# A change to a kernel

A Trainium2 kernel in raw Bass. Each change is traced through the code before it is run; then its result is given, and at the end why.

## The inputs

From the reference program:

~~~python
kernel_name = 'mk_flamingo_gated_d1_seqx_r4_e6a9f2'
~~~

The reference program's inputs, by name, type and shape:

~~~text
x: float32 [4, 512, 256]
ctx_1024: float32 [4, 1024, 256]
g_xattn: float32 [1]
g_ffn: float32 [1]
L0_xattn_cos: float32 [1024, 32]
L0_xattn_sin: float32 [1024, 32]
L0_xattn_ln_lat_g: float32 [256]
L0_xattn_ln_lat_b: float32 [256]
L0_xattn_ln_ctx_g: float32 [256]
L0_xattn_ln_ctx_b: float32 [256]
L0_xattn_Wq: float32 [256, 1024]
L0_xattn_Wkv: float32 [256, 2048]
L0_xattn_Wo: float32 [1024, 256]
L0_xattn_bo: float32 [256]
L0_ffn_w1: float32 [4, 256, 1024]
L0_ffn_b1: float32 [4, 1024]
L0_ffn_w2: float32 [4, 1024, 256]
L0_ffn_b2: float32 [4, 256]
L0_ffn_wr: float32 [256, 4]
L0_ffn_br: float32 [4]
~~~

## The kernel

This version passes the check below. Parts that the changes do not touch are left out, as marked.

~~~python
from contextlib import ExitStack
import concourse.bass as bass
from concourse import mybir
ALU = mybir.AluOpType
ACT = mybir.ActivationFunctionType
F32 = mybir.dt.float32
F32R = mybir.dt.float32r
EPS = 1e-5
CLIP = 11.0
EXP_LOW, EXP_HIGH = 1.6701700790245659e-05, 59874.14171519782
def flamingo_kernel(nc, x, ctx_in, g_xattn, g_ffn, cos, sin, lat_g, lat_b, ctx_g, ctx_b, w_q, w_kv, w_o, b_o,
                    w_1, b_1, w_2, b_2, w_r, b_r, out):
    P = 128
    B, N, D = x.shape
# ... lines 15 to 17 left out
    DH = 2 * HALF
    E, _, HID = w_1.shape
    KT = D // P
    UNITS = INNER // (4 * DH)
    UW = 4 * DH
    ST = S // P
    NT = N // P
# ... lines 25 to 27 left out
    PAIRS = 2 * UNITS
    MT = HID // P
    EARLY = (B - 1) * NT
    TS = 256
    SLOT_TILES = (2 * EARLY * P) // TS + E - 1
    JOBS = SLOT_TILES + E
    assert (P, KT, ST, NT, STEPS, DH, N) == (128, 2, 8, 4, ST, 64, 512)
    with ExitStack() as stack:
# ... lines 36 to 55 left out
        gb_sp = sb("gb_sp", [2, E * MT], F32R)
# ... lines 57 to 62 left out
        xacc = sb("xacc", [B * NT, D])
# ... lines 64 to 81 left out
        index = sb("index", [16])
# ... lines 83 to 85 left out
        route = sb("route", [2, EARLY], mybir.dt.int32)
        owner = sb("owner", [16], mybir.dt.int32)
        gate2 = sb("gate2", [2, EARLY])
        b1k = sb("b1k", [SLOT_TILES * MT])
        gbk = sb("gbk", [SLOT_TILES * MT])
# ... lines 91 to 101 left out
        b1t = sb("b1t", [E * MT])
        gb = sb("gb", [E * MT])
# ... lines 104 to 107 left out
        fgate = gates2[:, 3:4]
        f_logit = f_gates[:, 0:64].rearrange("p (t e) -> p t e", e=E)
        f_tmp = f_gates[:, 64:128].rearrange("p (t e) -> p t e", e=E)
        f_rank = f_gates[:, 128:192].rearrange("p (t e) -> p t e", e=E)
        f_gate = f_gates[:, 192:256].rearrange("p (t e) -> p t e", e=E)
        f_max = f_gates[:, 256:272]
        f_sum = f_gates[:, 272:288]
        f_inv = f_gates[:, 288:304]
# ... lines 116 to 120 left out
        csum = recip[:, 0:D]
        f_rows = lat_r[:]
        b2b = acc[:, 0, :].rearrange("p (e d) -> p e d", e=E)
# ... lines 124 to 175 left out
        l_tr = sem("l_tr")
# ... lines 177 to 205 left out
        o_ready = sem("o_ready")
# ... lines 207 to 230 left out
        ld_b2 = sem("ld_b2")
# ... lines 232 to 242 left out
        f_lout = sem("f_lout")
        f_chain = sem("f_chain")
        f_diff = sem("f_diff")
        f_exp = sem("f_exp")
# ... lines 247 to 259 left out
        y_out = sem("y_out")
        cs_mm = sem("cs_mm")
        cs_chain = sem("cs_chain")
        fin = sem("fin")
        stored = sem("stored")
# ... lines 265 to 270 left out
        def pair_no(b, p):
            return b * PAIRS + p
        QH = N // 2
# ... lines 274 to 280 left out
        def k_part(u, t, part):
            return kst[:, u % 2, :, part, t * P:(t + 1) * P]
        HALVES = 2 * B
        EH = EARLY // 2
        R_NORM, R_TURN = STEPS + 1, STEPS + 2
        R_RANK = R_TURN + EH + 1
        LATE_TILE = 4
# ... lines 288 to 291 left out
        def piece_of(piece, part):
            at = (piece // 2) * 4096 + part * 2048 + (piece % 2) * 1024
            return big[0][:, at:at + 1024]
# ... lines 295 to 307 left out
        def w_of(job, half, part):
            at = half * 4096 + part * 2048
            return big[job % 2][:, at:at + 2048]
        def attention(eng, before, step):
# ... lines 312 to 314 left out
            with eng.Fori(0, B - 1) as b:
# ... lines 316 to 318 left out
            for u in range(1, UNITS):
                for s in range(STEPS):
                    step(B - 1, u, s, True)
# ... lines 322 to 326 left out
        def next_pair(b, p):
            return (b, p + 1) if p + 1 < PAIRS else (b + 1, 0)
        block = stack.enter_context(nc.Block())
        @block.sync
        def _(sp):
            def bcast(v):
                return v.rearrange("(a n) -> a n", a=1).to_broadcast([P, v.shape[0]])
# ... lines 334 to 342 left out
            def load_wo(b, u, last):
# ... lines 344 to 347 left out
                for g in range(4):
                    half, h = g // 2, g % 2
                    at = h * DH + half * 32
                    sp.dma_start(w_raw[g * 32:(g + 1) * 32], w_o[u * UW:(u + 1) * UW, :].rearrange("(q p) n -> p q n", p=P)
                                 [at:at + 32]).then_inc(ld_wo, 16)
# ... lines 353 to 356 left out
            def before():
# ... lines 358 to 364 left out
                sp.dma_start(xacc[:, 0:NT, :], x[0].rearrange("(a p) d -> p a d", p=P)).then_inc(ld_x[0], 16)
# ... lines 366 to 378 left out
                for t in range(1, B):
                    sp.dma_start(xacc[:, t * NT:(t + 1) * NT, :], x[t].rearrange("(a p) d -> p a d", p=P)).then_inc(ld_x[1], 16)
            def step(b, u, s, last):
# ... lines 382 to 390 left out
                if last and i == STEPS:
                    sp.wait_ge(zeroed, 1)
                    sp.dma_start(xs_d[:].rearrange("(t p) d -> p t d", p=P),
                                 zeros.unsqueeze(1).to_broadcast([P, SLOT_TILES * TS // P, D])).then_inc(slots_clear, 16)
                if last and u == UNITS - 1:
# ... lines 396 to 398 left out
                    for piece, at in enumerate((1, 1, 4, 5)):
                        if s == at:
# ... lines 401 to 405 left out
            def load_piece(piece, e):
                sp.wait_ge(pv_done, (B - 1) * BS + BS - STEPS)
# ... lines 408 to 417 left out
            def load_weights(job):
# ... lines 419 to 425 left out
                for half in range(2):
                    if job == 1 and half == 0:
                        sp.wait_ge(p_ready, PIECES)
                    elif job < 3:
                        sp.wait_ge(den_ready if job == 2 else pv_done, B * (PAIRS if job == 2 else BS))
# ... lines 431 to 436 left out
                sp.dma_start(ys_d[k * TS:(k + 1) * TS, :].rearrange("(i p) d -> p i d", p=P),
                             y_st[:, k % 2, :].rearrange("p (i d) -> p i d", i=2)).then_inc(y_stored[k % 2], 16)
            attention(sp, before, step)
            load_weights(1)
            load_weights(2)
            sp.wait_ge(den_ready, B * PAIRS)
            sp.dma_start(b2b, b_2.rearrange("(a e) n -> a e n", a=1).to_broadcast([P, E, D])).then_inc(ld_b2, 16)
            for k in range(SLOT_TILES):
                if k:
                    store_slots(k - 1)
                    load_weights(k + 2)
                if k + 2 < SLOT_TILES:
                    load_slots(k + 2)
# ... lines 450 to 459 stand in the diff
            def ctx_scale(b, t):
                pool.wait_ge(c_ag, tile_no(b, t) + 1)
                g.tensor_tensor(c_rs[:, t % 4, 0:1], c_mv[:, t % 4, 1:2], eps[:, 0:1], ALU.add).then_inc(c_e1, 1)
                pool.wait_ge(c_e1, tile_no(b, t) + 1)
                g.tensor_tensor(c_rs[:, t % 4, 1:2], c_rs[:, t % 4, 0:1], mhalf[:, 0:1], ALU.pow).then_inc(c_rstd, 1)
            def lat_scale(b):
                pool.wait_ge(l_ag, b * NT + NT)
                v = l_mv[:, :, 1]
                e1, r, w, e2 = (l_rs[:, i, :] for i in range(4))
                n = [b * 6]
                def chain(ins):
                    n[0] = n[0] + 1
                    ins.then_inc(l_ch, 1)
                    pool.wait_ge(l_ch, n[0])
                chain(g.tensor_tensor(e1, v, eps[:, 0:NT], ALU.add))
                chain(g.tensor_tensor(r, e1, mhalf[:, 0:NT], ALU.pow))
                chain(g.tensor_tensor(w, r, r, ALU.mult))
                chain(g.tensor_tensor(w, w, v, ALU.mult))
                chain(g.tensor_tensor(w, w, eps[:, 0:NT], ALU.add))
                chain(g.tensor_tensor(e2, w, mhalf[:, 0:NT], ALU.pow))
                g.tensor_tensor(e1, e2, r, ALU.mult).then_inc(l_scale, 1)
            def wq_low(b, u):
                pool.wait_ge(wq_high, b * UNITS + u + 1)
                g.tensor_tensor(wq[:, 1], w_raw[:], wq[:, 0].bitcast(F32), ALU.subtract).then_inc(wq_ready, 1)
            def wo_low(b, u):
                pool.wait_ge(wo_high, b * UNITS + u + 1)
                g.tensor_tensor(wo[:, 1], w_raw[:], wo[:, 0].bitcast(F32), ALU.subtract).then_inc(wo_ready, 1)
            def rotate(b, u, t):
# ... lines 488 to 490 left out
                g.tensor_tensor(rot_s[:].rearrange("p (h a c) -> p h a c", h=4, a=2), kh[:, :, ::-1, :],
                                sinb[:, t].unsqueeze(1).to_broadcast([P, 4, 2, HALF]), ALU.mult).then_inc(rot2, 1)
                pool.wait_ge(rot1, n + 1)
                pool.wait_ge(rot2, n + 1)
                g.tensor_tensor(k_rot[:], rot_c[:], rot_s[:], ALU.add).then_inc(rot, 1)
            def rows_scale(lo, hi):
                pool.wait_ge(f_kept, hi // NT)
                n = hi - lo
                g.tensor_tensor(f_rs[:, 0, lo:hi], f_mv[:, lo:hi, 1], eps[:, 0:1].to_broadcast([P, n]), ALU.add).then_inc(f_eps, 1)
                pool.wait_ge(f_eps, 1 if lo == 0 else 2)
                g.tensor_tensor(f_rs[:, 1, lo:hi], f_rs[:, 0, lo:hi], mhalf[:, 0:1].to_broadcast([P, n]),
                                ALU.pow).then_inc(f_rstd, 1)
            def piece_low(piece):
                pool.wait_ge(p_high, piece + 1)
                g.tensor_tensor(piece_of(piece, 1), piece_raw(piece), piece_of(piece, 0).bitcast(F32),
                                ALU.subtract).then_inc(p_ready, 1)
            def scatter(n):
                j, r = (n // 2 + 4) % EARLY, n % 2
                if n == 0:
                    pool.wait_ge(r_routed, 1)
                    pool.wait_ge(slots_clear, 16)
                    pool.wait_ge(f_norm, EARLY)
                if n == 16:
                    pool.wait_ge(f_again, 4)
                g.indirect_dma_start(xs_d[:], bass.IndirectOffsetOnAxis(ap=route[:, r, j:j + 1], axis=0),
                                     x_row(j) if n < 16 else more[:, j, :], None,
                                     bounds_check=SLOT_TILES * TS - 1, oob_is_err=False).then_inc(scattered[n // 8], 16)
            def gather(n):
                if n == 0:
                    pool.wait_ge(y_stored[0], 16 * ((SLOT_TILES + 1) // 2))
                    pool.wait_ge(y_stored[1], 16 * (SLOT_TILES // 2))
                    pool.wait_ge(h_mm, SLOT_TILES * MT)
                j, r = n // 2, n % 2
                g.indirect_dma_start(y_row(n), None, ys_d[:],
                                     bass.IndirectOffsetOnAxis(ap=route[:, r, j:j + 1], axis=0),
                                     bounds_check=SLOT_TILES * TS - 1, oob_is_err=False).then_inc(gathered[n // 6], 16)
            def w_low(job, chunk):
                half, c = chunk // 4, chunk % 4
                cols = slice(c * 512, (c + 1) * 512)
                pool.wait_ge(w_high[half], (job - 1) * 4 + c + 1)
                low = g.tensor_tensor(w_of(job, half, 1)[:, cols], raw_of(job, half)[:, cols],
                                      w_of(job, half, 0)[:, cols].bitcast(F32), ALU.subtract)
                if c == 3:
                    low.then_inc(w_ready[half], 1)
            def before():
# ... lines 536 to 544 left out
                g.iota(index[:], pattern=[[1, 16]], base=0, channel_multiplier=0,
                       allow_small_or_imprecise_dtypes=True).then_inc(const2, 1)
                g.iota(spans[:], pattern=[[TS, 6]], base=0, channel_multiplier=0,
                       allow_small_or_imprecise_dtypes=True).then_inc(const2, 1)
                for t in range(SLOTS):
                    if t < ST:
                        ctx_scale(0, t)
                    if t == 3:
                        pool.wait_ge(const, 6)
                    if 0 <= t - 3 < ST:
                        rotate(0, 0, t - 3)
                    if t == 3:
                        lat_scale(0)
                    if t == 5:
                        wq_low(0, 0)
# ... lines 560 to 565 stand in the diff
                    wq_low(*next_unit(b, u))
                if s == 7:
                    wo_low(b, u)
                if not last and 0 <= i - SCALE < ST:
                    ctx_scale(b + 1, i - SCALE)
                if not last and i == L_NORM - 1:
                    lat_scale(b + 1)
                if last and i == STEPS:
# ... lines 574 to 587 stand in the diff
            attention(pool, before, step)
            for job in range(1, JOBS):
                for chunk in range(2 * 4):
# ... lines 591 to 599 stand in the diff
            def bcast(v):
                return v.rearrange("(a n) -> a n", a=1).to_broadcast([P, v.shape[0]])
            def k_split(b, u, t):
                act.wait_ge(k_tr, kv_no(b, u, t) + 1)
                a.activation(k_part(u, t, 0), tr[:, 0:UW].rearrange("p (j s) -> p j s", j=2), ACT.Copy).then_inc(k_out, 1)
            def kv_evac(b, u, t):
                act.wait_ge(kv_ready, kv_no(b, u, t) + 1)
                wait(act, rot, kv_no(b, u, t))
                a.activation(k_raw[:], kv[:, 0:UW], ACT.Copy).then_inc(kraw_out, 1)
                a.activation(val[:, u % 2, t, :], kv[:, UW:2 * UW], ACT.Copy).then_inc(kv_out, 1)
            def ctx_affine(b, t, bank, high=True):
                act.wait_ge(c_tr, tile_no(b, t) + 1)
                wait(act, c_ready, tile_no(b, t))
                for dst in ((ctx_t[:, 0, :, t * P:(t + 1) * P], c_aff) if high else (c_aff,)):
# ... lines 614 to 617 left out
            def lat_affine(b, hf, bank):
                act.wait_ge(l_tr, b * 2 + hf + 1)
# ... lines 620 to 648 left out
            def x_out(hf):
# ... lines 650 to 652 left out
                if hf >= EH:
                    if hf == EH:
                        act.wait_ge(wo_mm, B * UNITS * 2)
# ... lines 656 to 660 left out
            def w_round(job, chunk):
                half, c = chunk // 4, chunk % 4
                cols = slice(c * 512, (c + 1) * 512)
                if c == 0:
                    act.wait_ge(f_ldw[job % 2][half], 16 * ((job + 1) // 2))
                    if job > 1:
                        act.wait_ge((h_mm, y_mm)[half], (job - 1) * MT)
# ... lines 668 to 693 left out
            def step(b, u, s, last):
# ... lines 695 to 705 left out
                if c == 1 and not (is_first(b, u) and s == 1):
                    o_round(*((b, p - 1) if p else (b - 1, PAIRS - 1)))
# ... lines 708 to 718 left out
                if c == 1 and not (last and p == PAIRS - 1):
# ... lines 720 to 722 left out
                if last and i == R_RANK + 1:
                    act.wait_ge(f_diff, 1)
                    a.activation(f_tmp[:, 0:EARLY, :], f_logit[:, 0:EARLY, :], ACT.Exp).then_inc(f_exp, 1)
# ... lines 726 to 730 left out
            def gelu(n):
                job, m = n // MT, n % MT
# ... lines 733 to 735 left out
                at = n if routed else n - SLOT_TILES * MT
                bias = (b1k if routed else b1t)[:, at:at + 1]
                a.activation(h, h, ACT.Gelu, bias=bias).then_inc(h_act, 1)
            a.activation(gb[:], b1t[:], ACT.Gelu).then_inc(gb_done, 1)
            act.wait_ge(r_biased, 1)
            a.activation(gbk[:], b1k[:], ACT.Gelu).then_inc(gbk_done, 1)
            for n in range(JOBS * MT):
                job, m = n // MT, n % MT
                gelu(n)
                if job + 1 < JOBS:
                    w_round(job + 1, m)
                if n == 1:
                    o_round(B - 1, PAIRS - 1)
                if job + 1 < SLOT_TILES and m == 3:
# ... lines 750 to 756 stand in the diff
        def _(dve):
            v = nc.vector
            def ctx_stats(b, t):
                dve.wait_ge(ld_ctx[t % 4], b * (16 * ST // 4) + 16 * (t // 4 + 1))
                v.bn_stats(c_bn[:, t % 4, :], rows[:, t % 4, :]).then_inc(c_st, 1)
            def ctx_aggregate(b, t):
                v.bn_aggr(c_mv[:, t % 4, :], c_bn[:, t % 4, :]).then_inc(c_ag, 1)
            def ctx_norm(b, t):
                dve.wait_ge(c_rstd, tile_no(b, t) + 1)
                v.tensor_scalar(rows[:, t % 4, :], rows[:, t % 4, :], c_mv[:, t % 4, 0:1], c_rs[:, t % 4, 1:2],
                                ALU.subtract, ALU.mult).then_inc(c_norm, 1)
            def ctx_low(b, t):
                dve.wait_ge(c_affd, tile_no(b, t) + 1)
                v.tensor_tensor(ctx_t[:, 1, :, t * P:(t + 1) * P], c_aff[:], ctx_t[:, 0, :, t * P:(t + 1) * P].bitcast(F32),
                                ALU.subtract).then_inc(c_ready, 1)
            def ctx_split(t):
# ... lines 773 to 775 left out
                v.tensor_tensor(ctx_t[:, 1, :, t * P:(t + 1) * P], c_aff[:], ctx_t[:, 0, :, t * P:(t + 1) * P].bitcast(F32),
                                ALU.subtract).then_inc(c_ready, 1)
            def k_low(b, u, t):
                dve.wait_ge(k_out, kv_no(b, u, t) + 1)
                v.tensor_tensor(k_part(u, t, 1), tr[:, 0:UW].rearrange("p (j s) -> p j s", j=2),
                                k_part(u, t, 0).bitcast(F32), ALU.subtract).then_inc(k_ready, 1)
            def lat_stats(b, t):
                first = isinstance(b, int) and b == 0
                dve.wait_ge(ld_x[0 if first else 1], 16 if first else 16 * (B - 1))
                row = xacc[:, t, :] if isinstance(b, int) else xacc[:, bass.ds(b * NT + t, 1), :].rearrange("p a d -> p (a d)")
# ... lines 786 to 788 left out
            def lat_norm(b, t):
                dve.wait_ge(l_scale, b + 1)
                row = xacc[:, t, :] if isinstance(b, int) else xacc[:, bass.ds(b * NT + t, 1), :].rearrange("p a d -> p (a d)")
                v.tensor_scalar(lat_r[:, t, :], row, l_mv[:, t, 0:1], l_rs[:, 0, t:t + 1],
                                ALU.subtract, ALU.mult).then_inc(l_norm, 1)
            def lat_low(b, hf):
                dve.wait_ge(l_affd, b * 2 + hf + 1)
                sl = slice(hf * QH, (hf + 1) * QH)
                v.tensor_tensor(lat_t[:, 1, :, sl], l_aff[:], lat_t[:, 0, :, sl].bitcast(F32),
                                ALU.subtract).then_inc(l_ready, 1)
            def wkv_low(u):
                dve.wait_ge(wkv_h, u + 1)
                for w in range(2):
                    cols = slice(w * INNER + u * UW, w * INNER + (u + 1) * UW)
                    last = v.tensor_tensor(wkv[:, 1, :, cols], wkv_raw[:, u, :, w, :], wkv[:, 0, :, cols].bitcast(F32),
                                           ALU.subtract)
                last.then_inc(wkv_ready, 1)
            def rot_cos(b, u, t):
                wait(dve, k_tr, kv_no(b, u, t))
                dve.wait_ge(kv_out, kv_no(b, u, t) + 1)
                v.tensor_tensor(rot_c[:].rearrange("p (h c) -> p h c", h=8), kv[:, 0:UW].rearrange("p (h c) -> p h c", h=8),
                                cosb[:, t].unsqueeze(1).to_broadcast([P, 8, HALF]),
                                ALU.mult).then_inc(rot1, 1)
            def q_low(b, p):
                dve.wait_ge(q_high, pair_no(b, p) + 1)
                v.tensor_tensor(q_sp[:, p % 2, 1, :], mi[:], q_sp[:, p % 2, 0, :].bitcast(F32), ALU.subtract).then_inc(q_ready, 1)
# ... lines 815 to 818 left out
            def sums(b, u, s, i):
# ... lines 820 to 823 left out
                if c == 1:
                    wait(dve, den_ready, q)
                    v.tensor_tensor(acc[:, i, :], prob[:, 0, i, :], prob[:, 1, i, :], ALU.add).then_inc(summed[i], 1)
                else:
                    dve.wait_ge(summed[i], q * 3 + c - 1)
                    v.tensor_tensor(acc[:, i, :], acc[:, i, :], prob[:, s % 2, i, :], ALU.add).then_inc(summed[i], 1)
            def reciprocals(b, p):
# ... lines 831 to 834 left out
                for to in range(2):
                    for half in range(2):
                        last = v.reciprocal(rc[to * DH:(to + 1) * DH, half * 8:(half + 1) * 8],
# ... lines 838 to 840 left out
                v.transpose(recip[:], rc[:].unsqueeze(2).to_broadcast([P, N // 32, 32])).then_inc(rec_done, 1)
            def normalise(b, p):
                dve.wait_ge(pv_done, (pair_no(b, p) + 1) * CH)
                dve.wait_ge(rec_done, pair_no(b, p) + 1)
                v.tensor_tensor(recip[:], pv[:], recip[:], ALU.mult).then_inc(o_norm, 1)
            def o_low(b, p):
                dve.wait_ge(o_high, pair_no(b, p) + 1)
                v.tensor_tensor(o_sp[:, 1, p % 2, :], recip[:], o_sp[:, 0, p % 2, :].bitcast(F32),
                                ALU.subtract).then_inc(o_ready, 1)
            def residual(b, u, hf):
                dve.wait_ge(wo_mm, (b * UNITS + u) * 2 + hf + 1)
                if isinstance(b, int):
                    dst = xacc[:, b * NT + 2 * hf:b * NT + 2 * hf + 2, :]
                else:
                    dst = xacc[:, bass.ds(b * NT + 2 * hf, 2), :]
                v.scalar_tensor_tensor(dst, mi[:].rearrange("p (a d) -> p a d", a=2), tgate, dst,
                                       ALU.mult, ALU.add).then_inc(wo_out, 1)
            def before():
                for t in range(SLOTS):
# ... lines 860 to 869 left out
                    if t == 2:
                        dve.wait_ge(ld_rope, 16 * 2)
                        v.tensor_scalar(sinb[:, :, 0, :], sinb[:, :, 1, :], -1.0, None, ALU.mult).then_inc(const, 1)
# ... lines 873 to 890 left out
            def step(b, u, s, last):
# ... lines 892 to 895 left out
                last_pair = (b, p - 1) if p else (b - 1, PAIRS - 1)
                has_last = not (is_first(b, u) and s < CH)
                if c == 2 and not (last and p == PAIRS - 1):
# ... lines 899 to 931 left out
                if last and i == R_RANK + 2:
# ... lines 933 to 966 left out
                if last and i == R_RANK:
                    rank_gates(0, EARLY)
                if last and i == R_RANK + 2:
                    last_gates(0, EARLY)
                    route_done()
                if last and i == R_RANK + 3:
                    route_owners()
                if last and i == R_RANK + 4:
                    route_biases()
                if last and i == R_RANK + 7:
# ... lines 977 to 981 left out
            def rows_bias(j, first):
                if first == 0:
                    dve.wait_ge(ld_bo, 16)
                row = row_at(xacc, j)
                v.scalar_tensor_tensor(row, bo_b[:], tgate, row, ALU.mult, ALU.add).then_inc(f_bias, 1)
            def rows_stats(j, t):
                v.bn_stats(f_bn[:, t, :], row_at(xacc, j)).then_inc(f_stat, 1)
# ... lines 989 to 994 left out
            def rows_norm(hf):
                dve.wait_ge(f_rstd, 1 if hf < EH else 2)
                if hf == 0:
                    dve.wait_ge(c_tr, B * ST)
                if hf == EH + 1:
                    dve.wait_ge(f_tr, EH + 1)
                for i in range(2):
# ... lines 1002 to 1005 left out
                    v.tensor_scalar(dst, xacc[:, j, :], f_mv[:, j, 0:1], f_rs[:, 1, j:j + 1],
                                    ALU.subtract, ALU.mult).then_inc(f_norm, 1)
            def rows_again():
                dve.wait_ge(scattered[0], 16 * 8)
                for j in range(4):
                    v.tensor_scalar(more[:, j, :], xacc[:, j, :], f_mv[:, j, 0:1], f_rs[:, 1, j:j + 1],
                                    ALU.subtract, ALU.mult).then_inc(f_again, 1)
            def logits(hf, src):
                dve.wait_ge(f_lmm, hf + 1)
                v.tensor_tensor(f_logit[:, 2 * hf:2 * hf + 2, :], src.rearrange("p (t e) -> p t e", e=E),
                                brb[:].unsqueeze(1).to_broadcast([P, 2, E]), ALU.add).then_inc(f_lout, 1)
            n_chain = [0]
            def chain(ins):
# ... lines 1019 to 1032 stand in the diff
                            ins = v.tensor_tensor(to[:, :, e0:e1], lg[:, :, j:j + 1].to_broadcast([P, R, e1 - e0]),
                                                  lg[:, :, e0:e1], op)
                    chain(ins)
                    if j:
# ... lines 1037 to 1052 stand in the diff
                before_me = tr[:, UW:UW + EARLY * E].rearrange("p (t e) -> p t e", e=E)
                totals = tr[:, UW + EARLY * E:UW + 2 * EARLY * E].rearrange("p (t e) -> p e t", e=E)
                chain(v.tensor_reduce(r_num, totals, mybir.AxisListType.X, ALU.add))
                chain(v.tensor_tensor(r_over, r_num.unsqueeze(2).to_broadcast([P, E, 6]),
                                      spans[:].unsqueeze(1).to_broadcast([P, E, 6]), ALU.is_gt))
                chain(v.tensor_reduce(r_tiles, r_over, mybir.AxisListType.X, ALU.add))
                chain(v.tensor_scalar(r_base[:, 0:1], r_tiles[:, 0:1], 0.0, None, ALU.mult))
                for e in range(1, E):
                    chain(v.tensor_tensor(r_base[:, e:e + 1], r_base[:, e - 1:e], r_tiles[:, e - 1:e], ALU.add))
                v.scalar_tensor_tensor(r_pos, r_base.unsqueeze(1).to_broadcast([P, EARLY, E]), float(TS), before_me,
                                       ALU.mult, ALU.add).then_inc(r_read, 1)
            def route_done():
                dve.wait_ge(r_read, 1)
                rank, gate = f_rank[:, 0:EARLY, :], f_gate[:, 0:EARLY, :]
                v.scalar_tensor_tensor(r_sel[:, 0], rank, 0.0, r_pos, ALU.is_equal, ALU.mult)
                chain(v.scalar_tensor_tensor(r_sel[:, 1], rank, 1.0, r_pos, ALU.is_equal, ALU.mult))
                chain(v.tensor_reduce(r_slot, r_sel, mybir.AxisListType.X, ALU.add))
                v.tensor_copy(route[:], r_slot).then_inc(r_routed, 1)
                v.scalar_tensor_tensor(r_sel[:, 0], rank, 0.0, gate, ALU.is_equal, ALU.mult)
                chain(v.scalar_tensor_tensor(r_sel[:, 1], rank, 1.0, gate, ALU.is_equal, ALU.mult))
                chain(v.tensor_reduce(gate2[:], r_sel, mybir.AxisListType.X, ALU.add))
            def route_owners():
                chain(v.tensor_tensor(r_after, index[:, 0:SLOT_TILES].unsqueeze(2).to_broadcast([P, SLOT_TILES, E - 1]),
                                      r_base[:, 1:E].unsqueeze(1).to_broadcast([P, SLOT_TILES, E - 1]), ALU.is_ge))
                chain(v.tensor_reduce(r_owner, r_after, mybir.AxisListType.X, ALU.add))
                v.tensor_copy(owner[:, 0:SLOT_TILES], r_owner).then_inc(r_owned, 1)
            def route_biases():
                b1e = b1t[:].rearrange("p (e m) -> p e m", e=E)
                for e in range(E):
                    ins = v.scalar_tensor_tensor(r_bias[:, e], r_owner.unsqueeze(2).to_broadcast([P, SLOT_TILES, MT]), float(e),
                                                 b1e[:, e].unsqueeze(1).to_broadcast([P, SLOT_TILES, MT]),
                                                 ALU.is_equal, ALU.mult)
                chain(ins)
                v.tensor_reduce(b1k[:].rearrange("p (k m) -> p k m", m=MT), r_bias.rearrange("p e k m -> p k m e"),
                                mybir.AxisListType.X, ALU.add).then_inc(r_biased, 1)
            def slots_low(k):
                dve.wait_ge(s_high, k + 1)
                v.tensor_tensor(x_k[:, k % 2, 1], tr[:].rearrange("p (k n) -> p k n", k=KT), x_k[:, k % 2, 0].bitcast(F32),
                                ALU.subtract).then_inc(s_ready, 1)
            attention(dve, before, step)
            def x_low(hf):
                dve.wait_ge(f_raw, hf + 1)
# ... lines 1095 to 1105 stand in the diff
                v.tensor_copy(gb_sp[:, 0, :], gb[:]).then_inc(gbh, 1)
                dve.wait_ge(gbh, 1)
                v.tensor_tensor(gb_sp[:, 1, :], gb[:], gb_sp[:, 0, :].bitcast(F32), ALU.subtract).then_inc(gb_ready, 1)
            def biases(e):
                dve.wait_ge(cs_mm, e + 1)
                ins = v.tensor_tensor(csum, yb[(e + 1) % 2][0][:, 0:D], csum, ALU.add)
                ins.then_inc(cs_out, 1)
                dve.wait_ge(cs_out, e + 1)
                if e == E - 1:
                    chain(v.tensor_scalar(csum, csum, fgate, None, ALU.mult))
            def hidden(n):
                dve.wait_ge(h_act, n + 1)
                wait(dve, y_mm, n - 3)
                routed = n // MT < SLOT_TILES
                w = TS if routed else N
                at = n if routed else n - SLOT_TILES * MT
                c = (gbk if routed else gb)[:, at:at + 1]
                src, dst = hb[n % 4][:, 0:w], hid_sp[:, n % 4]
                v.tensor_scalar(dst[:, 0, 0:w], src, c, None, ALU.subtract).then_inc(h_high, 1)
                dve.wait_ge(h_high, n + 1)
                v.scalar_tensor_tensor(dst[:, 1, 0:w], src, c, dst[:, 0, 0:w].bitcast(F32),
                                       ALU.subtract, ALU.subtract).then_inc(h_ready, 1)
            def copy_slots(k):
                dve.wait_ge(y_mm, (k + 1) * MT)
                wait(dve, y_stored[k % 2], 16 * (k // 2))
# ... lines 1131 to 1136 stand in the diff
                                           ALU.mult, ALU.add).then_inc(y_out, 1)
            def collect(j):
                if j % 3 == 0:
                    dve.wait_ge(gathered[j // 3], 16 * 6)
                for r in range(2):
                    row = xacc[:, j, :]
                    v.scalar_tensor_tensor(row, y_row(2 * j + r), gate2[:, r, j:j + 1], row, ALU.mult, ALU.add).then_inc(y_took, 1)
# ... lines 1144 to 1152 stand in the diff
                hidden(n)
                if n == 0:
                    reciprocals(B - 1, PAIRS - 1)
                    normalise(B - 1, PAIRS - 1)
                if n == 2:
                    o_low(B - 1, PAIRS - 1)
                if n in (7, 10):
                    residual(B - 1, UNITS - 1, (n - 7) // 3)
                if job + 1 < SLOT_TILES and m == 3:
                    slots_low(job + 1)
                if m == 2 and 1 <= job <= SLOT_TILES:
                    copy_slots(job - 1)
                if job == 1 and m >= 4:
                    dve.wait_ge(wo_out, B * UNITS * 2)
                    rows_stats(EARLY + m - 4, m - 4)
                    dve.wait_ge(f_stat, EARLY + m - 3)
                    rows_aggregate(m - 4)
                    if m == MT - 1:
                        rows_keep(B - 1)
                if job in (LATE_TILE - 1, LATE_TILE) and m == 5:
                    rows_norm(EH + job - LATE_TILE + 1)
                if job in (LATE_TILE, LATE_TILE + 1) and m == 6:
# ... lines 1175 to 1201 stand in the diff
            def three(dst, lhs, rhs, start, stop, **kw):
                mm(dst, lhs(0), rhs(0), start=start, stop=False, **kw)
                mm(dst, lhs(0), rhs(1), start=False, stop=False, **kw)
                return mm(dst, lhs(1), rhs(0), start=False, stop=stop, **kw)
            def ctx_turn(b, t, bank):
                pe.wait_ge(c_norm, tile_no(b, t) + 1)
                for k in range(KT):
                    last = nc.tensor.transpose(bank[:, k * P:(k + 1) * P], rows[:, t % 4, k * P:(k + 1) * P], ident[:])
                last.then_inc(c_tr, 1)
            def lat_turn(b, hf, bank):
                pe.wait_ge(l_norm, b * NT + 2 * hf + 2)
                for i in range(2):
                    for k in range(KT):
                        last = nc.tensor.transpose(bank[:, k * QH + i * P:k * QH + (i + 1) * P],
                                                   lat_r[:, 2 * hf + i, k * P:(k + 1) * P], ident[:])
                last.then_inc(l_tr, 1)
# ... lines 1218 to 1251 left out
            def values(b, u, s):
# ... lines 1253 to 1255 left out
                for i in range(2):
                    pe.wait_ge(clamped[i], step_no(b, u, s) + 1)
                    for g in range(4):
                        half, h = g // 2, g % 2
                        at = (2 * j + h) * DH + half * 32
                        last = mm(pv[g * 32:(g + 1) * 32, :], val[:, u % 2, 2 * c + i, at:at + 32],
                                  prob[:, s % 2, i, h * N:(h + 1) * N], start=c == 0 and i == 0, stop=c == CH - 1 and i == 1)
                last.then_inc(pv_done, 1)
            def denominators(b, p):
                for i in range(2):
                    pe.wait_ge(summed[i], (pair_no(b, p) + 1) * 3)
                    for g in range(4):
                        half, h = g // 2, g % 2
                        at = h * N + half * QH
                        last = mm(mi[g * 32:(g + 1) * 32, 0:QH], ones[:, 0:32], acc[:, i, at:at + QH],
                                  start=i == 0, stop=i == 1)
                last.then_inc(den_ready, 1)
            def project(b, u, hf):
                pe.wait_ge(o_ready, pair_no(b, 2 * u + 1) + 1)
# ... lines 1275 to 1296 left out
            def count_slots():
                pe.wait_ge(r_masked, 1)
                pe.wait_ge(const2, 3)
                at = UW + EARLY * E
                mm(tr[:, UW:at], tri[:], r_mask, start=True, stop=False)
                for t in range(EARLY - 1):
                    left = EARLY - 1 - t
                    mm(tr[:, UW + (t + 1) * E:at].rearrange("p (t e) -> p t e", e=E), ones[:],
                       r_mask[:, t:t + 1, :].to_broadcast([P, left, E]), start=False, stop=t == EARLY - 2)
                mm(tr[:, at:at + EARLY * E], ones[:], r_mask, start=True, stop=True).then_inc(r_count, 1)
            def router(hf, bank, at):
                pe.wait_ge(f_raw, hf + 1)
                for i in range(2):
                    for k in range(KT):
                        last = mm(bank[:, (at + i) * E:(at + i + 1) * E], xt_raw[:, k, i * P:(i + 1) * P], wrt[:, k, :],
# ... lines 1312 to 1331 left out
            def step(b, u, s, last):
# ... lines 1333 to 1341 left out
                if last and i == R_RANK:
                    pe.wait_ge(f_lout, EH)
                if last and i == R_RANK + 3:
# ... lines 1345 to 1355 left out
                if c == 0 and not (is_first(b, u) and s == 0):
                    pe.wait_ge(q_ready, pair_no(b, p) + 1)
                    wait(pe, wo_out, (b * UNITS + u) * 2 - (2 if s == 0 else 0))
                    denominators(*((b, p - 1) if p else (b - 1, PAIRS - 1)))
# ... lines 1360 to 1363 left out
                if c == 1 and not (last and p == PAIRS - 1):
# ... lines 1365 to 1374 left out
                if last and R_TURN <= i < R_TURN + EH:
                    pe.wait_ge(k_ready, kv_no(nb, nu, s - 1) + 1 if s else kv_no(b, u, ST - 1) + 1)
                    wait(pe, f_lout, i - R_TURN)
                    x_turn(i - R_TURN)
                if last and i == R_RANK + 1:
                    pe.wait_ge(k_ready, kv_no(nb, nu, s - 1) + 1)
                    count_slots()
                if last and i == BS - 1:
                    pe.wait_ge(k_ready, B * BS)
                    slots_turn(0)
            attention(pe, before, step)
            values(B - 1, UNITS - 1, STEPS - 1)
            w1v = [big[i][:, 0:4096].rearrange("p (l k n) -> p l k n", l=2, k=KT) for i in range(2)]
            w2v = [big[i][:, 4096:8192].rearrange("p (l m n) -> p l m n", l=2, m=MT) for i in range(2)]
            def hidden(n):
                job, m = n // MT, n % MT
# ... lines 1391 to 1398 left out
                if n == 3:
                    pe.wait_ge(o_norm, B * PAIRS)
# ... lines 1401 to 1405 left out
            def outputs(n):
                job, m = n // MT, n % MT
                e = job - SLOT_TILES
                pe.wait_ge(h_ready, n + 1)
                if m == 0:
# ... lines 1411 to 1414 left out
                    elif e == 0:
                        pe.wait_ge(f_lout, HALVES)
                        pe.wait_ge(s_ready, SLOT_TILES)
                    else:
                        pe.wait_ge(cs_out, e)
                        if e > 1:
                            pe.wait_ge(y_out, (e - 1) * NT)
                for i in range(2 if e < 0 else NT):
                    bank = yb[1][job % 2] if e < 0 else yb[e % 2][i // 2]
                    last = three(bank[:, (i % 2) * D:(i % 2 + 1) * D],
                                 lambda l: hid_sp[:, n % 4, l, i * P:(i + 1) * P],
                                 lambda l: w2v[job % 2][:, l, m, :], m == 0 and i % 2 == 0, m == MT - 1 and i % 2 == 1,
                                 skip_group_check=True)
                last.then_inc(y_mm, 1)
            def biases(e):
# ... lines 1430 to 1432 left out
                else:
                    pe.wait_ge(y_out, e * NT)
                for m in range(MT):
                    last = three(yb[(e + 1) % 2][0][:, 0:D],
                                 lambda l: gb_sp[:, l, e * MT + m:e * MT + m + 1].to_broadcast([P, P]),
                                 lambda l: w2v[(SLOT_TILES + e) % 2][:, l, m, :], m == 0, m == MT - 1)
                last.then_inc(cs_mm, 1)
            denominators(B - 1, PAIRS - 1)
# ... lines 1441 to 1443 left out
            for n in range(JOBS * MT):
                job, m = n // MT, n % MT
                outputs(n)
                if n + 3 < JOBS * MT:
                    hidden(n + 3)
                if job + 1 < SLOT_TILES and m == 0:
                    if job > LATE_TILE:
                        pe.wait_ge(f_xready, min(job - LATE_TILE, 2))
                    pe.wait_ge(s_ready, job + 1)
                    slots_turn(job + 1)
                if n == 5:
                    project(B - 1, UNITS - 1, 0)
                if n == 8:
                    pe.wait_ge(wo_out, B * UNITS * 2 - 1)
                    project(B - 1, UNITS - 1, 1)
                if job in (LATE_TILE, LATE_TILE + 1) and m == 3:
                    pe.wait_ge(s_ready, job + 2)
                    x_turn(EH + job - LATE_TILE)
                if job in (LATE_TILE, LATE_TILE + 1) and m == 6:
                    pe.wait_ge(wo_out, B * UNITS * 2)
# ... lines 1464 to 1470 stand in the diff
          "L0_ffn_w1", "L0_ffn_b1", "L0_ffn_w2", "L0_ffn_b2", "L0_ffn_wr", "L0_ffn_br"]
def kernel(**inputs):
    import numpy as np
    import concourse.bacc as bacc
    from concourse.bass_utils import run_bass_kernel_spmd
    nc = bacc.Bacc("TRN2", target_bir_lowering=False, num_devices=1)
    arrays, args = {}, []
    for name in INPUTS:
        value = np.ascontiguousarray(inputs[name])
        arrays[f"in_{name}"] = value
        args.append(nc.dram_tensor(f"in_{name}", value.shape, mybir.dt.from_np(value.dtype), kind="ExternalInput").ap())
    shape = inputs["x"].shape
    args.append(nc.dram_tensor("out", shape, F32, kind="ExternalOutput").ap())
    flamingo_kernel(nc, *args)
    return run_bass_kernel_spmd(nc, [arrays], core_ids=[0]).results[0]["out"]
~~~

## The check

Each version is built for the chip and then run in the instruction-level simulator with its race detector on. The run must end, and the outputs must be finite and agree with the reference within bounds. A version can fail by a data race, a semaphore race, a deadlock, NaN or inf, wrong values, a read of memory that it has not written, or a refusal by the build. The simulator fills memory that was never written with NaN and refuses most reads of bytes that still belong to an earlier tile.

## Change 1, to the kernel above

~~~diff
--- before.py
+++ after.py
@@ -450,10 +450,13 @@
             store_slots(SLOT_TILES - 1)
             load_weights(JOBS - 2)
             load_weights(JOBS - 1)
-            for t in range(NT):
+            for t in range(B - 1):
                 sp.wait_ge(fin, t + 1)
                 sp.dma_start(out[t].rearrange("(a p) d -> p a d", p=P), xacc[:, t * NT:(t + 1) * NT, :]).then_inc(stored, 16)
-            sp.wait_ge(stored, 16 * NT)
+            for i in range(NT):
+                sp.wait_ge(y_out, (E - 1) * NT + i + 1)
+                sp.dma_start(out[B - 1][i * P:(i + 1) * P, :], xacc[:, EARLY + i, :]).then_inc(stored, 16)
+            sp.wait_ge(stored, 16 * (B - 1 + NT))
         @block.gpsimd
         def _(pool):
             g = nc.gpsimd
@@ -560,6 +563,9 @@
             def step(b, u, s, last):
                 i = u * STEPS + s
                 make = not (last and u == UNITS - 1)
+                if last and R_RANK + 3 <= i < R_RANK + 7:
+                    for n in range(2):
+                        scatter((i - R_RANK - 3) * 2 + n)
                 if make:
                     rotate(*next_unit(b, u), s)
                 if s == 3 and make:
@@ -574,14 +580,9 @@
                     pool.wait_ge(c_ready, B * ST)
                     g.memset(zeros, 0.0).then_inc(zeroed, 1)
                     rows_scale(0, EARLY)
-                if last and R_RANK + 3 <= i < R_RANK + 7:
-                    for n in range(3):
-                        scatter((i - R_RANK - 3) * 3 + n)
-                if last and i == R_RANK + 7:
-                    for n in range(12, 16):
-                        scatter(n)
-                if last and i == R_RANK + 8:
-                    for n in range(16, 2 * EARLY):
+                if last and R_RANK + 7 <= i < R_RANK + 10:
+                    lo, hi = ((8, 14), (14, 20), (20, 24))[i - R_RANK - 7]
+                    for n in range(lo, hi):
                         scatter(n)
                 if last and u == UNITS - 1 and PIECE <= s < PIECE + PIECES:
                     piece_low(s - PIECE)
@@ -591,9 +592,9 @@
                     w_low(job, chunk)
                     if job == 3 and chunk == 0:
                         rows_scale(EARLY, B * NT)
-                if SLOT_TILES < job < JOBS - 1:
-                    for n in range(EARLY):
-                        gather((job - SLOT_TILES - 1) * EARLY + n)
+                    if SLOT_TILES < job and chunk == 3:
+                        for n in range(8):
+                            gather((job - SLOT_TILES - 1) * 8 + n)
         @block.scalar
         def _(act):
             a = nc.scalar
@@ -750,7 +751,7 @@
                     slots_round(job + 1)
                 if job in (LATE_TILE, LATE_TILE + 1) and m == 6:
                     x_out(EH + job - LATE_TILE)
-                if job == LATE_TILE + 3 and m == 0:
+                if job == LATE_TILE + 4 and m == 4:
                     act.wait_ge(f_diff, 2)
                     a.activation(f_tmp[:, EARLY:, :], f_logit[:, EARLY:, :], ACT.Exp).then_inc(f_exp, 1)
         @block.vector
@@ -1019,14 +1020,15 @@
                 n_chain[0] += 1
                 ins.then_inc(f_chain, 1)
                 dve.wait_ge(f_chain, n_chain[0])
-            def rank_gates(lo, hi):
+            def rank_gates(lo, hi, part=None):
                 R = hi - lo
                 lg, rank, more = f_logit[:, lo:hi, :], f_rank[:, lo:hi, :], f_tmp[:, lo:hi, :]
-                dve.wait_ge(f_lout, hi // 2)
-                if lo == 0:
-                    dve.wait_ge(l_tr, 2 * B)
-                chain(v.tensor_reduce(f_max[:, lo:hi], lg, mybir.AxisListType.X, ALU.max))
-                for j in range(E):
+                if part in (None, 0):
+                    dve.wait_ge(f_lout, hi // 2)
+                    if lo == 0:
+                        dve.wait_ge(l_tr, 2 * B)
+                    chain(v.tensor_reduce(f_max[:, lo:hi], lg, mybir.AxisListType.X, ALU.max))
+                for j in range(E) if part is None else range(part, part + 1):
                     to = rank if j == 0 else more
                     for e0, e1, op in ((0, j + 1, ALU.is_gt), (j + 1, E, ALU.is_ge)):
                         if e1 > e0:
@@ -1037,16 +1039,19 @@
                         chain(v.tensor_tensor(rank, rank, more, ALU.add))
                 if lo == 0:
                     v.tensor_scalar(r_mask, rank, 2.0, None, ALU.is_lt).then_inc(r_masked, 1)
-                v.tensor_tensor(lg, lg, f_max[:, lo:hi].unsqueeze(2).to_broadcast([P, R, E]), ALU.subtract).then_inc(f_diff, 1)
-            def last_gates(lo, hi):
+                if part in (None, E - 1):
+                    v.tensor_tensor(lg, lg, f_max[:, lo:hi].unsqueeze(2).to_broadcast([P, R, E]), ALU.subtract).then_inc(f_diff, 1)
+            def last_gates(lo, hi, part=None):
                 R = hi - lo
-                dve.wait_ge(f_exp, 1 if lo == 0 else 2)
                 rank, gate = f_rank[:, lo:hi, :], f_gate[:, lo:hi, :]
-                chain(v.scalar_tensor_tensor(gate, rank, 2.0, f_tmp[:, lo:hi, :], ALU.is_lt, ALU.mult))
-                chain(v.tensor_reduce(f_sum[:, lo:hi], gate, mybir.AxisListType.X, ALU.add))
-                chain(v.reciprocal(f_inv[:, lo:hi], f_sum[:, lo:hi]))
-                chain(v.scalar_tensor_tensor(gate, gate, fgate, f_inv[:, lo:hi].unsqueeze(2).to_broadcast([P, R, E]),
-                                             ALU.mult, ALU.mult))
+                if part in (None, 0):
+                    dve.wait_ge(f_exp, 1 if lo == 0 else 2)
+                    chain(v.scalar_tensor_tensor(gate, rank, 2.0, f_tmp[:, lo:hi, :], ALU.is_lt, ALU.mult))
+                    chain(v.tensor_reduce(f_sum[:, lo:hi], gate, mybir.AxisListType.X, ALU.add))
+                if part in (None, 1):
+                    chain(v.reciprocal(f_inv[:, lo:hi], f_sum[:, lo:hi]))
+                    chain(v.scalar_tensor_tensor(gate, gate, fgate, f_inv[:, lo:hi].unsqueeze(2).to_broadcast([P, R, E]),
+                                                 ALU.mult, ALU.mult))
             def route_slots():
                 dve.wait_ge(r_count, 1)
                 dve.wait_ge(const2, 3)
@@ -1095,11 +1100,12 @@
                 sl = slice((hf - EH) * QH, (hf - EH + 1) * QH)
                 v.tensor_tensor(x_t[:, 1, :, sl], tr[:].rearrange("p (k n) -> p k n", k=KT), x_t[:, 0, :, sl].bitcast(F32),
                                 ALU.subtract).then_inc(f_xready, 1)
-            def b2_sum():
-                dve.wait_ge(ld_b2, 16)
-                dve.wait_ge(o_ready, B * PAIRS)
-                chain(v.tensor_tensor(csum, b2b[:, 0, :], b2b[:, 1, :], ALU.add))
-                for e in range(2, E):
+            def b2_sum(e):
+                if e == 0:
+                    dve.wait_ge(ld_b2, 16)
+                    dve.wait_ge(o_ready, B * PAIRS)
+                    chain(v.tensor_tensor(csum, b2b[:, 0, :], b2b[:, 1, :], ALU.add))
+                else:
                     chain(v.tensor_tensor(csum, csum, b2b[:, e, :], ALU.add))
             def gelu_b1():
                 dve.wait_ge(gb_done, 1)
@@ -1131,6 +1137,8 @@
                 v.tensor_copy(y_st[:, k % 2, :], yb[1][k % 2]).then_inc(y_copied, 1)
             def combine(e):
                 dve.wait_ge(y_mm, (SLOT_TILES + e + 1) * MT)
+                if e == E - 1:
+                    dve.wait_ge(fin, B)
                 for i in range(NT):
                     row, gate = xacc[:, EARLY + i, :], f_gate[:, EARLY + i, e:e + 1]
                     v.scalar_tensor_tensor(row, yb[e % 2][i // 2][:, (i % 2) * D:(i % 2 + 1) * D], gate, row,
@@ -1144,9 +1152,10 @@
                     dve.wait_ge(y_took, 2 * j + r + 1)
             def finish(t):
                 if t == B - 1:
-                    dve.wait_ge(y_out, E * NT)
+                    dve.wait_ge(y_out, (E - 1) * NT)
                 dst = xacc[:, t * NT:(t + 1) * NT, :]
                 v.tensor_tensor(dst, dst, csum.unsqueeze(1).to_broadcast([P, NT, D]), ALU.add).then_inc(fin, 1)
+            COLLECT = [4, 6, 7] + [MT + m for m in (0, 1, 3, 4, 6, 7)] + [2 * MT + m for m in (0, 1, 2)]
             dve.wait_ge(gbk_done, 1)
             for n in range(JOBS * MT):
                 job, m = n // MT, n % MT
@@ -1175,27 +1184,27 @@
                     x_low(EH + job - LATE_TILE)
                 if job in (LATE_TILE + 1, LATE_TILE + 2) and m == 1:
                     logits(EH + job - LATE_TILE - 1, mi[:, 0:2 * E])
-                if job == LATE_TILE + 2 and m == 4:
-                    rank_gates(EARLY, B * NT)
-                if job == LATE_TILE + 3 and m == 4:
-                    last_gates(EARLY, B * NT)
-                if job == LATE_TILE + 4 and m == 4:
-                    b2_sum()
-                if job == LATE_TILE + 5 and m == 4:
+                if job in (LATE_TILE + 2, LATE_TILE + 3) and m in (0, 5):
+                    rank_gates(EARLY, B * NT, (job - LATE_TILE - 2) * 2 + m // 5)
+                if job == LATE_TILE + 5 and m in (0, 5):
+                    last_gates(EARLY, B * NT, m // 5)
+                if job == LATE_TILE + 6 and m in (0, 4, 6):
+                    b2_sum((0, 0, 0, 0, 2, 0, 3)[m])
+                if job == LATE_TILE + 7 and m == 5:
                     gelu_b1()
                 e = job - SLOT_TILES
                 if e > 0 and m == 2:
                     combine(e - 1)
-                if e >= 0 and m == 5:
+                if 0 <= e < E - 1 and m == 5 or e == E - 1 and m == 3:
                     biases(e)
-                if e in (1, 2) and m in (3, 6, 7):
-                    j = (e - 1) * 6 + (0, 0, 0, 0, 0, 0, 2, 4)[m]
-                    collect(j)
-                    collect(j + 1)
-                if e == E - 1 and m in (5, 6, 7):
-                    finish(m - 5)
+                at = (e - 1) * MT + m
+                if at in COLLECT:
+                    collect(COLLECT.index(at))
+                if e == E - 1 and m in (4, 5, 6):
+                    finish(m - 4)
+                if e == E - 1 and m == 7:
+                    finish(B - 1)
             combine(E - 1)
-            finish(B - 1)
         @block.tensor
         def _(pe):
             mm = nc.tensor.matmul
@@ -1464,7 +1473,7 @@
                     if job > LATE_TILE:
                         pe.wait_ge(f_lout, HALVES - 1)
                     router(EH + job - LATE_TILE, mi, 0)
-                if job >= SLOT_TILES and m == 3:
+                if SLOT_TILES <= job < JOBS - 1 and m == 3 or job == JOBS - 1 and m == 0:
                     biases(job - SLOT_TILES)
 INPUTS = ["x", "ctx_1024", "g_xattn", "g_ffn", "L0_xattn_cos", "L0_xattn_sin", "L0_xattn_ln_lat_g", "L0_xattn_ln_lat_b",
           "L0_xattn_ln_ctx_g", "L0_xattn_ln_ctx_b", "L0_xattn_Wq", "L0_xattn_Wkv", "L0_xattn_Wo", "L0_xattn_bo",
~~~

### Trace

1. The hunks, in order.
- SP: the first B-1 output stores wait on `fin`; the last batch goes in NT row stores gated by `y_out`; the final count becomes B-1+NT on `stored`.
- Pool step: eight scatters move to the front of the step, two per trip.
- Pool step: the remaining scatters go 6, 6, 4 over R_RANK+7 to +9.
- Pool jobs: gathers become 8 per job after chunk 3 (`gathered`, `y_row`).
- ACT: the late Exp moves to job LATE_TILE+4, m 4 (`f_tmp`, `f_exp`).
- DVE: `rank_gates` and `last_gates` gain `part` (`f_max`, `f_rank`, `f_lout`, `f_diff`).
- DVE: `b2_sum(e)` is cut in three (`csum`).
- DVE: `combine(E-1)` waits `fin`; `finish(B-1)` waits (E-1)*NT on `y_out`; a `COLLECT` list is added.
- DVE job loop: all of these but `combine` are called at new places.
- PE: the last `biases` moves from m 3 to m 0 (yb[0][0], `cs_mm`).

2. Constants. The 64-column slices viewed as `(t e)` and the old finish calls t = 0..2 plus B-1 fit B=4, NT=4, E=4. The old `for t in range(NT)` output loop covers all batches only with B=NT. EARLY=12, EH=6, HALVES=8. The schedule uses MT=8, since `finish` reaches m=7 and chunks run 0..7. SLOT_TILES = 3072/256 + 3 = 15, JOBS=19, LATE_TILE=4, R_RANK=17.

3. Output stores. DVE finishes t=0,1,2 at job 18, m 4,5,6 and t=3 at m 7. SP waits `fin` 1,2,3, then `y_out` 13,14,15,16. Could row 12 be stored before its csum? `finish(B-1)` increments `fin` to 4, and `combine(3)` opens with `dve.wait_ge(fin, B)` before its first increment to 13. Each store therefore sees a final row. The stored total is 16*(3+4), which matches seven DMAs.

4. Scatters. Steps 20..23 issue n=0..7, step 24 issues 8..13, step 25 issues 14..19, step 26 issues 20..23: all 24 once. Does moving them before `rotate` make a cycle? `scatter(0)` waits `r_routed`, raised by `route_done` on DVE at step 19, and step 19 precedes the rotate of step 20. The printed waits of the routing chain (`f_exp` at step 18, `count_slots` at step 18) lie at or before that point. `rows_again` needs `scattered[0]` at 128, which is n=0..7, issued by step 23. n=16 still waits `f_again` 4. The call site of `rows_again` is left out, but nothing printed contradicts it.

5. Gathers. Job 16 chunk 3 issues n=0..7, job 17 issues 8..15, job 18 issues 16..23. Collect positions are 4,6,7 | 8,9,11,12,14,15 | 16,17,18 for j=0..11. j=6 at position 12 is DVE n=140 and needs n=12..17, so it needs pool job 18 chunk 3. That chunk needs ACT `w_round(18,3)` after gelu(139), and DVE is already past hidden(139). That wait closes. The `y_row` layout is left out; its printed guards are `y_stored` and `h_mm` at 120.

6. PE `biases(3)` at n=144 waits `y_out` 12. `combine(2)` is at DVE n=146, requiring gelu(146); PE issued hidden(146) at n=143. `combine(2)` also needs `y_mm` 144, which outputs(143) completes. DVE `biases(3)` at n=147 needs hidden(147), issued on PE at n=144 before `biases`. No cycle stands here.

7. Rank split, part values. Jobs 6 and 7 with m 0 and 5 give (job-6)*2 + m//5 = 0,1,2,3, one column per call. `rank_gates(EARLY, B * NT, 0)` at job 6, m 0 executes `dve.wait_ge(f_lout, hi // 2)`, with hi=16, so it waits for 8. Who raises `f_lout`? Only `logits`, a DVE instruction: `... ALU.add).then_inc(f_lout, 1)`.

8. Where is the eighth increment? The late calls are `if job in (LATE_TILE + 1, LATE_TILE + 2) and m == 1: logits(EH + job - LATE_TILE - 1, mi[:, 0:2 * E])`. Job 5, m 1 gives logits(6); job 6, m 1 gives logits(7). The early rows supply EH=6, as `pe.wait_ge(f_lout, EH)` expects at R_RANK. At job 6, m 0 the count is 6+1=7.

9. Could a left-out call supply an eighth earlier? PE's `pe.wait_ge(f_lout, HALVES - 1)` before router(7) at job 5, m 6 fits 7 after logits(6), since router(7) overwrites `mi`. The eighth needs router(7) and then logits(7), which stands at job 6, m 1. The count is thus 7 when DVE reaches the wait.

10. DVE n=48 (job 6, m 0) blocks on its own queue for an increment that its own instruction at n=49 must make. The Trainium skill states that the VectorE queue is strict FIFO, so logits(7) cannot pass the wait. The old call sat at m 4, after m 1, and was satisfied. ACT and PE then stop as well: outputs(49) needs `h_ready` 50, from DVE hidden(49).

11. The other moved pieces. `last_gates` at job 9 follows Exp at job 8, m 4, which follows `f_diff` from part 3 at job 7, m 5. `b2_sum` takes 0, 2, 3 at m 0, 4, 6 of job 10, so all four bias rows are added. `gelu_b1` at job 11 precedes `biases(0)` at job 15. These would hold if DVE got that far.

12. Weighing. The self-wait on `f_lout` is met on every schedule at job 6, before the new gathers, collects and stores. The only changed accesses ahead of it are the respaced scatters, and no printed line shows a fault there. The forecast is a deadlock, with DVE waiting for `f_lout` 8 while the count stays at 7.

Verdict before the run: it deadlocks (chance of passing: 3 in 100).

### Result

The version deadlocked.

~~~text
DeadlockException: Deadlock detected!
simulate(): machine quiescent with 56 timeline(s) still parked — deadlock:
  core 0 I-10450: parked on SemWait { wait: SyncWait { sync_type: semaphore, id: 235, ant_name: Some("h_ready"), wait_mode: sem_ge_imm, wait_value: Some(50), wait_reg: None }, receive_overhead_ns: 29 }
  core 0 I-10468
~~~

## Trying a fix

Steps 7 to 10 found this fault. The cut message shows a wait for `h_ready` 50, matching `outputs(49)`, which step 10 predicts stops behind DVE. The first `rank_gates` part must follow `logits(7)`; moving it to m 2 supplies that while keeping the split.

~~~diff
--- before.py
+++ after.py
@@ -1185,5 +1185,5 @@
                 if job in (LATE_TILE + 1, LATE_TILE + 2) and m == 1:
                     logits(EH + job - LATE_TILE - 1, mi[:, 0:2 * E])
-                if job in (LATE_TILE + 2, LATE_TILE + 3) and m in (0, 5):
+                if job in (LATE_TILE + 2, LATE_TILE + 3) and m in (2, 5):
                     rank_gates(EARLY, B * NT, (job - LATE_TILE - 2) * 2 + m // 5)
                 if job == LATE_TILE + 5 and m in (0, 5):
~~~

At job 6, m 2, `logits(7)` has been issued, so `f_lout` can reach 8. `m // 5` still gives parts 0, 1, 2, 3, and part 3 stays before the Exp at job 8. The gathers, collects and row stores run for the first time now. Their printed counts close, but the `y_row` layout is left out, and the gathers start earlier in job 16, so a hidden overlap is the main risk. Chance of passing: 80 in 100.

The patched version passed the check.

The pass confirms that with the wait after `logits(7)` the run ends with right values; the patched version was not run on a chip. The patch cures the fault and keeps the four-part split. It gives up two trips of earliness for parts 0 and 2, though only part 0 needed the shift: at job 7 the count is already 8. The risk named from the left-out `y_row` layout did not show. No other hunk was tested alone.

## Why change 1 failed

A wait may stand on an engine only after those of its own instructions that supply the count. The old kernel had the same wait, but called it at m 4 of job 6, after `logits(7)` at m 1. The Trainium skill says that the VectorE queue is strict FIFO, and the code put the wait ahead of the only instruction that gives the eighth increment. A chip would hang too (not run).

The trace in hindsight. The forecast of a deadlock was right. Steps 7 to 10 decided it, and they hold. Step 2 inferred B, E and MT from use, and the message fits MT=8. Step 4 left the call site of `rows_again` open and step 5 the layout of `y_row`. The patched version keeps the new scatter and gather schedules, so its pass answers those doubts for the simulator. It also bears out the stores of step 3, the collects of step 5, the moved biases of step 6 and the moved pieces of step 11, all run together.

To carry over. When a block that holds a semaphore wait is moved earlier in an engine's program, find the instruction that gives the last needed increment. If it runs on the same engine, it must stand before the wait in program order; if it runs elsewhere, it must not depend on an instruction that this engine issues after the wait.
